# A change to a kernel

A Trainium2 kernel in raw Bass. Each change is traced through the code before it is run; then its result is given, and at the end why.

## The inputs

From the reference program:

~~~python
kernel_name = 'mk_flamingo_gated_d2_seqx_r4_9dbcd0'
~~~

The reference program's inputs, by name, type and shape:

~~~text
x: float32 [8, 512, 256]
ctx_1024: float32 [8, 512, 256]
g_xattn: float32 [2]
g_ffn: float32 [2]
L0_xattn_gamma_media: float32 [256]
L0_xattn_beta_media: float32 [256]
L0_xattn_gamma_lat: float32 [256]
L0_xattn_beta_lat: float32 [256]
L0_xattn_Wq: float32 [256, 1024]
L0_xattn_bq: float32 [1024]
L0_xattn_Wkv: float32 [256, 2048]
L0_xattn_bkv: float32 [2048]
L0_xattn_Wo: float32 [1024, 256]
L0_xattn_bo: float32 [256]
L0_ffn_Wg: float32 [256, 16]
L0_ffn_w1: float32 [16, 256, 1024]
L0_ffn_w2: float32 [16, 1024, 256]
L1_xattn_w_q: float32 [256, 256]
L1_xattn_w_k: float32 [256, 256]
L1_xattn_w_v: float32 [256, 256]
L1_xattn_w_o: float32 [256, 256]
L1_ffn_gate_w: float32 [8, 256]
L1_ffn_gate_bias: float32 [8]
L1_ffn_w1: float32 [8, 512, 256]
L1_ffn_w2: float32 [8, 256, 512]
L1_ffn_w3: float32 [8, 512, 256]
L1_ffn_sw1: float32 [512, 256]
L1_ffn_sw2: float32 [256, 512]
L1_ffn_sw3: float32 [512, 256]
~~~

## The kernel

This version passes the check below. Parts that the changes do not touch are left out, as marked.

~~~python
from contextlib import ExitStack
import numpy as np
import concourse.bass as bass
from concourse import mybir
ALU = mybir.AluOpType
ACT = mybir.ActivationFunctionType
AX = mybir.AxisListType
F32 = mybir.dt.float32
F32R = mybir.dt.float32r
I32 = mybir.dt.int32
P = 128
B, S, D = 8, 512, 256
TB = S // P
NT = B * TB
DC = D // P
BANK = 512
# ... lines 17 to 19 left out
KV0 = 2 * S
KT0 = KV0 // P
def mm3(pe, out, l_hi, l_lo, r_hi, r_lo, start, stop):
    pe.matmul(out, l_hi, r_hi, start=start, stop=False)
    pe.matmul(out, l_hi, r_lo, start=False, stop=False)
    return pe.matmul(out, l_lo, r_hi, start=False, stop=stop)
def known(v, value):
    return isinstance(v, int) and v == value
def flat(ap):
    n = len(ap.shape) - 1
    names = "abcd"[:n]
    return ap.rearrange(f"p {' '.join(names)} -> p ({' '.join(names)})") if n > 1 else ap
# ... lines 32 to 38 stand in the diff
        def sem(name):
            return ctx.enter_context(nc.semaphore("a_" + name))
        w_stage = sb("w_stage", [P, 2, 2, DC, DH0])
        wqk = [sb("wqk_hi", [P, 2, 2, DC, DH0], F32R), sb("wqk_lo", [P, 2, 2, DC, DH0], F32R)]
        wv = [sb("wv_hi", [P, DC, INNER], F32R), sb("wv_lo", [P, DC, INNER], F32R)]
        wo = [sb("wo_hi", [P, H0, D], F32R), sb("wo_lo", [P, H0, D], F32R)]
        cols = sb("cols", [P, 4, DC])
# ... lines 46 to 59 left out
        zero = sb("zero", [P, 1024])
# ... lines 61 to 71 left out
        pj = ctx.enter_context(nc.psum_tensor("a_pj", [P, 2, BANK], F32))
# ... lines 73 to 75 left out
        cleared = sem("cleared")
        w_load = [sem("w_load_A"), sem("w_load_B")]
# ... lines 78 to 82 left out
        set_up = sem("set_up")
# ... lines 84 to 94 left out
        max_done = sem("max_done")
# ... lines 96 to 121 left out
        def at(v4, i):
# ... lines 123 to 156 left out
        def _(sp):
            dma = nc.sync.dma_start
            with nc.allow_non_contiguous_dma(reason="columns of biases, once"):
                for i, a in enumerate((gm, bm, gl, bl)):
                    dma(cols[:, i, :], a.rearrange("(c p) -> p c", p=P)).then_inc(loaded, 16)
                dma(bias[:, :, 0], bq_d.rearrange("(h p) -> p h", p=P)).then_inc(loaded, 16)
                dma(bias[:, :, 1], bkv_d[0:INNER].rearrange("(h p) -> p h", p=P)).then_inc(loaded, 16)
                dma(bias[:, :, 2], bkv_d[INNER:].rearrange("(h p) -> p h", p=P)).then_inc(loaded, 16)
            dma(tbo[:], bo_d.rearrange("(o d) -> o d", o=1).to_broadcast([P, D])).then_inc(loaded, 16)
            dma(tg[:, 0:2], g_x.rearrange("(o d) -> o d", o=1).to_broadcast([P, 2])).then_inc(loaded, 16)
            dma(tg[:, 2:4], g_f.rearrange("(o d) -> o d", o=1).to_broadcast([P, 2])).then_inc(loaded, 16)
            dma(prob[:, 0:2, :], wv_v).then_inc(loaded, 16)
            dma(prob[:, 2:4, :].rearrange("p a (h n) -> p (a h) n", n=D), wo_v).then_inc(loaded, 16)
            def load_tokens(b):
                dma(x_in[:, 0:TB, :], at(cv, b)).then_inc(x_load, 16)
                dma(x_in[:, TB:, :], at(xv, b)).then_inc(x_load, 16)
            def load_w(n, h, par):
                dma(w_stage[:, par, 0], at(wq_v, h)).then_inc(w_load[par], 16)
                dma(w_stage[:, par, 1], at(wk_v, h)).then_inc(w_load[par], 16)
# ... lines 176 to 179 left out
            load_w(2, 2, 0)
            sp.wait_ge(w_split, 2)
            load_w(3, 3, 1)
            sp.wait_ge(set_up, 1)
# ... lines 184 to 189 stand in the diff
                    dma(at(x1v, b - 1), x_acc[:]).then_inc(stored, 16)
                last = known(b, B - 1)
                if not last:
                    sp.wait_ge(acc_init, b + 1)
# ... lines 194 to 200 left out
            batch(0)
            with sp.Fori(1, B - 1) as b:
                batch(b)
            batch(B - 1)
# ... lines 205 to 211 stand in the diff
            for i, value in enumerate((-0.5, EPS, DH0 ** -0.5, 0.0)):
                g.memset(consts[:, i:i + 1], value).then_inc(consts_set, 1)
            def const(i, shape):
                return consts[:, i:i + 1].to_broadcast(shape)
            def split_w(n, par, after):
                pool.wait_ge(w_load[par], after)
# ... lines 218 to 220 left out
                g.tensor_tensor(q, q, const(2, [P, DC * DH0]), ALU.mult).then_inc(w_step, 1)
# ... lines 222 to 225 left out
            def inverse_std(b):
# ... lines 227 to 230 left out
                g.tensor_tensor(vtmp[:], lat, lat, ALU.mult).then_inc(ln_step, 1)
                pool.wait_ge(ln_step, 5 * b + 2)
                g.tensor_tensor(vtmp[:], vtmp[:], flat(mv[:, TB:, 1:2]), ALU.mult).then_inc(ln_step, 1)
# ... lines 234 to 238 left out
                g.tensor_tensor(lat, lat, vtmp[:], ALU.mult).then_inc(rstd_ready, 1)
# ... lines 240 to 255 left out
        def _(act):
            a = nc.scalar.activation
            act.wait_ge(loaded, 16 * N_CONST)
            a(tg[:], tg[:], ACT.Tanh).then_inc(big_hi, 1)
            a(flat(wv[0][:]), flat(prob[:, 0:2, :]), ACT.Copy).then_inc(big_hi, 1)
            a(flat(wo[0][:]), flat(prob[:, 2:4, :]), ACT.Copy).then_inc(big_hi, 1)
            def use_bank(use, u, bank, n, par):
                kind, j = use
                src = pj[:, bank, :]
# ... lines 265 to 269 left out
                if kind == "qk":
                    i = min(j, 1)
                    a(qk_dst(0, j, 1 - par), src, ACT.Identity, bias=qk_bias[:, 1 - par, i:i + 1]).then_inc(hi_done, 1)
                elif kind == "v":
                    a(flat(v[0][:, 2 * j:2 * j + 2, :]), src, ACT.Copy).then_inc(hi_done, 1)
                elif kind == "pro":
                    c, half = j % 2, j // 2
                    a(kvT[0][:, c, half * S:(half + 1) * S], src, ACT.Identity,
                      bias=cols[:, 2 * half + 1, c:c + 1], scale=cols[:, 2 * half, c:c + 1]).then_inc(hi_done, 1)
                else:
                    a(inv_row[:], src, ACT.Copy).then_inc(inv_row_done, 1)
            def prob_high(n, qt):
                for half in range(2):
                    act.wait_ge(t_full, 8 * n + 2 * qt + half + 1)
                    a(pT[0][:, 4 * half:4 * half + 4, qt * P:(qt + 1) * P],
                      ps_t[:, half, :].rearrange("p (k q) -> p k q", k=4), ACT.Copy).then_inc(t_hi, 1)
            def exp(n, qt, par):
                act.wait_ge(max_done, 4 * n + qt + 1)
# ... lines 288 to 329 left out
        def _(dve):
            ve = nc.vector
            def lo(out, ps, hi_ap, bias_ap=None):
                if bias_ap is None:
                    return ve.tensor_tensor(out, ps, hi_ap.bitcast(F32), ALU.subtract)
                return ve.scalar_tensor_tensor(out, ps, bias_ap, hi_ap.bitcast(F32), ALU.add, ALU.subtract)
            def use_bank(use, u, k, bank, n, par, b):
                kind, j = use
                src = pj[:, bank, :]
# ... lines 339 to 342 left out
                if kind == "qk":
                    i = min(j, 1)
                    lo(qk_dst(1, j, 1 - par), src, qk_dst(0, j, 1 - par), qk_bias[:, 1 - par, i:i + 1]).then_inc(pj_out, 1)
                elif kind == "v":
                    lo(flat(v[1][:, 2 * j:2 * j + 2, :]), src, flat(v[0][:, 2 * j:2 * j + 2, :])).then_inc(pj_out, 1)
                elif kind == "pro":
                    c, half = j % 2, j // 2
                    ve.tensor_scalar(src, src, cols[:, 2 * half, c:c + 1],
                                     cols[:, 2 * half + 1, c:c + 1], ALU.mult, ALU.add).then_inc(affine_done, 1)
                    dve.wait_ge(affine_done, 4 * b + j + 1)
                    span = slice(half * S, (half + 1) * S)
                    lo(kvT[1][:, c, span], src, kvT[0][:, c, span]).then_inc(pj_out, 1)
                elif kind == "out":
# ... lines 356 to 358 left out
                    part = flat(x_acc[:, 2 * j:2 * j + 2, :])
                    ve.scalar_tensor_tensor(part, src, tg[:, 0:1], part, ALU.mult, ALU.add).then_inc(pj_out, 1)
                else:
                    dve.wait_ge(inv_row_done, n)
                    dve.wait_ge(pj_full, u + 2)
                    ve.tensor_tensor(o_norm[:], pj[:, 1 - bank, :], inv_row[:], ALU.mult).then_inc(pj_out, 2)
# ... lines 365 to 368 left out
            def prob_low(n, qt):
                for half in range(2):
                    dve.wait_ge(t_hi, 8 * n + 2 * qt + half + 1)
                    dst = pT[1][:, 4 * half:4 * half + 4, qt * P:(qt + 1) * P]
                    src = pT[0][:, 4 * half:4 * half + 4, qt * P:(qt + 1) * P]
                    lo(dst, ps_t[:, half, :].rearrange("p (k q) -> p k q", k=4), src).then_inc(t_out, 1)
# ... lines 375 to 473 left out
        def _(pe):
# ... lines 475 to 493 left out
            def use_bank(use, u, bank, n, par, b, hp, between=None):
                kind, j = use
                dst = pj[:, bank, :]
# ... lines 497 to 508 left out
                elif kind == "v":
                    for kt in (2 * j, 2 * j + 1):
                        for c in range(DC):
                            two = slice(hp * 256, hp * 256 + 256) if isinstance(hp, int) else bass.ds(hp * 256, 256)
# ... lines 513 to 515 left out
                elif kind == "pro":
                    c, half = j % 2, j // 2
# ... lines 518 to 612 left out
def normalise_and_score(nc, name, x_dram, wg_d, E, K, z, logits):
    with ExitStack() as ctx:
        def sb(n, shape, dt=F32):
            return ctx.enter_context(nc.sbuf_tensor(name + n, shape, dt))
        def sem(n):
            return ctx.enter_context(nc.semaphore(name + n))
# ... lines 619 to 630 left out
        def pairs(batch):
# ... lines 632 to 658 left out
        def _(pe):
            t_ = nc.tensor
# ... lines 661 to 683 left out
        def _(dve):
            ve = nc.vector
            def measure(b, i, par):
                dve.wait_ge(x_load[par], 16 * i + 16)
                if b >= 2:
                    dve.wait_ge(z_ready, TB * (b - 1))
                statistics(dve, ve, x[:, b], stats[:, par], mv[:, par], var[:, par], TB, b, bn_done, aggr_done, stats_ready)
# ... lines 691 to 738 left out
def layer0_route(nc, x1_dram, wg_d, K, tg, z, row_i, route_row, route_w):
    with ExitStack() as ctx:
        def sb(name, shape, dt=F32):
            return ctx.enter_context(nc.sbuf_tensor("r_" + name, shape, dt))
        def sem(name):
            return ctx.enter_context(nc.semaphore("r_" + name))
# ... lines 745 to 786 left out
def layer0_experts(nc, z, row_i, d_in, w1_d, w2_d, d_out, K):
    with ExitStack() as ctx:
        def sb(name, shape, dt=F32):
            return ctx.enter_context(nc.sbuf_tensor("e_" + name, shape, dt))
        def sem(name):
            return ctx.enter_context(nc.semaphore("e_" + name))
        def psum(name, banks):
            return ctx.enter_context(nc.psum_tensor("e_" + name, [P, banks, BANK], F32))
# ... lines 795 to 798 left out
        rows = sb("rows", [P, 2, CT0, D])
# ... lines 800 to 823 left out
        def _(sp):
            def load_w1(e, par):
                nc.sync.dma_start(w1_in[:, par], e_at(w1_v, e)).then_inc(w1_load[par], 16)
            def step(e, i, par):
# ... lines 828 to 832 left out
                nc.sync.dma_start(rows[:, par], e_at(in_v, e)).then_inc(row_load[par], 16)
# ... lines 834 to 864 left out
        def _(act):
            a = nc.scalar.activation
            def split_w1(e, i, par):
# ... lines 868 to 870 left out
                a(flat(w1[0][:, par]), flat(w1_in[:, par]), ACT.Copy).then_inc(w1_hi, 1)
            def split_w2(e, i, par):
# ... lines 873 to 875 left out
                a(flat(w2[0][:, par]), flat(w2_in[:, par]), ACT.Copy).then_inc(w2_hi, 1)
            def rows_hi(e, par):
                act.wait_ge(t_full, e + 1)
                a(flat(rT[0][:, par]), ps_t[:, 0, :], ACT.Copy).then_inc(t_hi, 1)
# ... lines 880 to 893 left out
        def _(dve):
# ... lines 895 to 903 left out
            def step(e, i, par):
                for j in range(HB):
                    dve.wait_ge(h_hi, HB * e + j + 1)
                    part = slice(2 * j, 2 * j + 2)
# ... lines 908 to 919 left out
        def _(pe):
            t_ = nc.tensor
# ... lines 922 to 961 left out
H1, DH1 = 16, 16
PAIRS = H1 // 2
KT1 = S // P
VW = 66
AHEAD = 4
STEPS = B * PAIRS
def layer1_attention(nc, x1_dram, ctx_d, wqT_d, wkT_d, wvT_d, woT_d, route_row, route_w, d_out, tg, x3_dram, qk_dram, K):
    with ExitStack() as ctx:
        def sb(name, shape, dt=F32):
            return ctx.enter_context(nc.sbuf_tensor("c_" + name, shape, dt))
        def sem(name):
            return ctx.enter_context(nc.semaphore("c_" + name))
        prob = sb("prob", [P, KT1, 2, S])
# ... lines 975 to 981 stand in the diff
        c_in = sb("c_in", [P, TB, D])
        stats, mv = sb("stats", [P, TB, 6]), sb("mv", [P, TB, 2])
        var, rstd = sb("var", [P, TB]), sb("rstd", [P, TB])
        cT = [sb("cT_hi", [P, DC, S], F32R), sb("cT_lo", [P, DC, S], F32R)]
        yT = [sb("yT_hi", [P, DC, S], F32R), sb("yT_lo", [P, DC, S], F32R)]
# ... lines 987 to 993 stand in the diff
        max_rows = [sb("max_hi", [4, 2, S], F32R), sb("max_lo", [4, 2, S], F32R)]
        pT = [sb("pT_hi", [P, KT1 - 1, 2, S], F32R), sb("pT_lo", [P, KT1 - 1, 2, S], F32R)]
        zero_col = sb("zero_col", [P, 1])
        o_raw = sb("o_raw", [VW, 2, S])
        o_inv, o_parts = sb("o_inv", [P, 2, TB, 2]), sb("o_parts", [P, 2, TB, 2, 2 * DH1])
        o_q = sb("o_q", [P, TB, D])
        oT = [sb("oT_hi", [P, DC, S], F32R), sb("oT_lo", [P, DC, S], F32R)]
        ps_m = ctx.enter_context(nc.psum_tensor("c_max", [P, 2, BANK], F32))
        ps_s = ctx.enter_context(nc.psum_tensor("c_scores", [P, 2, BANK], F32))
        ps_v = ctx.enter_context(nc.psum_tensor("c_values", [P, 2, BANK], F32))
        ps_x = ctx.enter_context(nc.psum_tensor("c_side", [P, 2, BANK], F32))
        w_load, w_hi, w_lo, set_up, cleared = (sem(n) for n in ("w_load", "w_hi", "w_lo", "set_up", "cleared"))
# ... lines 1006 to 1008 left out
        staged = sem("staged")
        rows_set = [sem(f"rows_set{i}") for i in range(4)]
        m_full, max_done = sem("m_full"), sem("max_done")
# ... lines 1012 to 1029 left out
        TURN = {name: j for j, name in enumerate(names)}
        HIGH = {name: j for j, name in enumerate(name for name in names if name[0] in ("ctx", "k", "v", "y", "q", "back", "max"))}
        def side(name):
            return ps_x[:, TURN[name] % 2, :]
        STAGED = {name: j for j, name in enumerate(name for name in names if name[0] in "qk")}
        def v_place(b, kt, part):
            window = v_cols[:, b % 2, kt]
            return bass.AP(tensor=window.tensor, offset=window.offset + DH1 * part, ap=[window.ap[0], [2 * VW, PAIRS], [VW + 2 * DH1, 2], [1, DH1]])
        def per_head(two_tiles, t):
# ... lines 1039 to 1044 stand in the diff
            dma = nc.sync.dma_start
            def load_x(b):
                dma(x[:, b % 4], xv[:, b]).then_inc(x_load, 16)
            def load_ctx(b):
                dma(c_in[:], cv[:, b]).then_inc(c_load, 16)
# ... lines 1050 to 1076 stand in the diff
                for odd in range(2):
                    for part in range(2):
                        at = 64 * odd + 32 + part
                        dma(q_rows[at:at + 1, pairs].bitcast(F32), max_rows[part][2 * odd:2 * odd + 2, g % 2].bitcast(F32)).then_inc(max_set[g % 2], 16)
# ... lines 1081 to 1091 stand in the diff
            keep("k", 1, 0)
            sp.wait_ge(x_full, TURN["ctx", 1, 0] + 1)
# ... lines 1094 to 1101 stand in the diff
            load_ctx(2)
            keep("k", 0, 1)
            keep("k", 1, 1)
            set_max(0)
            for b in range(B):
                more, soon = b + 1 < B, b + 2 < B
                if b:
                    set_rows(3, b)
                    if more:
                        keep("k", 1, b + 1)
                set_max(4 * b + 1)
                if more:
                    keep("q", 0, b + 1)
                    keep("q", 1, b + 1)
# ... lines 1116 to 1137 left out
        def _(pool):
# ... lines 1139 to 1144 left out
            def add_experts(b, t):
# ... lines 1146 to 1149 left out
                g.tensor_tensor(y[:, t], y[:, t], route_w[:, k:k + 1].to_broadcast([P, D]), ALU.mult).then_inc(weighed, 1)
                pool.wait_ge(weighed, k + 1)
                g.tensor_tensor(x[:, b % 4, t], x[:, b % 4, t], y[:, t], ALU.add).then_inc(x2_done, 1)
            def inverse_std(b):
# ... lines 1154 to 1156 left out
                g.tensor_tensor(rstd[:], var[:], K.neg_half[:].to_broadcast([P, TB]), ALU.pow).then_inc(rstd_ready, 1)
                pool.wait_ge(rstd_ready, b + 1)
                g.tensor_tensor(nb[:], flat(mv[:, :, 0:1]), rstd[:], ALU.mult).then_inc(scaled, 1)
                pool.wait_ge(scaled, b + 1)
                g.tensor_tensor(nb[:], zero_col[:].to_broadcast([P, TB]), nb[:], ALU.subtract).then_inc(negated, 1)
            def prob_low(n, kt):
                pool.wait_ge(hi_act, 3 * n + kt)
                g.tensor_tensor(flat(pT[1][:, kt - 1]), flat(prob[:, kt]), flat(pT[0][:, kt - 1]).bitcast(F32), ALU.subtract).then_inc(lo_pool, 1)
# ... lines 1165 to 1171 stand in the diff
            inverse_std(0)
            for t in range(TB):
                fetch(1, t)
            for t in range(TB):
                add_experts(1, t)
            inverse_std(1)
            for n in range(STEPS):
                b, s = n // PAIRS, n % PAIRS
# ... lines 1180 to 1193 left out
        def _(act):
            a = nc.scalar.activation
            def side_high(name, dst):
                act.wait_ge(x_full, TURN[name] + 1)
                a(dst, side(name), ACT.Copy).then_inc(x_hi, 1)
            def turn_high(kind, c, b):
                side_high((kind, c, b), (cT if kind == "ctx" else yT)[0][:, c])
# ... lines 1201 to 1207 stand in the diff
                    act.wait_ge(values_done, 3 * PAIRS * (b - 1))
                act.wait_ge(x_full, TURN["v", i, b] + 1)
                src = side(("v", i, b))
                a(v_place(b, 2 * i, 0), per_head(src, 0), ACT.Copy)
                a(v_place(b, 2 * i + 1, 0), per_head(src, 1), ACT.Copy).then_inc(x_hi, 1)
            def back_high(c, b):
                side_high(("back", c, b), oT[0][:, c])
            def max_high(g):
# ... lines 1216 to 1219 left out
                a(max_rows[0][:, g % 2], side(name)[0:4], ACT.Copy).then_inc(x_hi, 1)
            def normalise(b):
                act.wait_ge(negated, b + 1)
                for t in range(TB):
                    a(y[:, t], x[:, b % 4, t], ACT.Identity, bias=nb[:, t:t + 1], scale=rstd[:, t:t + 1]).then_inc(y_ready, 1)
# ... lines 1225 to 1231 left out
            def prob_high(n, kt):
# ... lines 1233 to 1235 left out
                a(flat(pT[0][:, kt - 1]), flat(prob[:, kt]), ACT.Copy).then_inc(hi_act, 1)
            def copy_sums(f):
                act.wait_ge(values_done, 3 * f + 3)
                if f >= 2:
# ... lines 1240 to 1253 stand in the diff
            turn_high("y", 0, 0)
            turn_high("y", 1, 0)
            project_high("q", 0, 0)
            project_high("q", 1, 0)
            turn_high("ctx", 0, 1)
            turn_high("ctx", 1, 1)
            project_high("k", 0, 1)
            project_high("k", 1, 1)
            max_high(0)
# ... lines 1263 to 1269 stand in the diff
                exp(n, 0)
                if n >= 2:
                    copy_sums(n - 2)
                if s == 5 and soon:
# ... lines 1274 to 1303 left out
        def _(dve):
            ve = nc.vector
            def lo(out, value, hi):
                return ve.tensor_tensor(out, value, hi.bitcast(F32), ALU.subtract)
            def turn_low(kind, c, b):
                name = (kind, c, b)
                dve.wait_ge(x_hi, HIGH[name] + 1)
                both = cT if kind == "ctx" else yT
                lo(both[1][:, c], side(name), both[0][:, c]).then_inc(x_out, 1)
            def project_low(kind, c, b):
                name = (kind, c, b)
                dve.wait_ge(x_hi, HIGH[name] + 1)
                lo(stage[:, 1], side(name), stage[:, 0]).then_inc(x_out, 1)
            def value_low(i, b):
                dve.wait_ge(x_hi, HIGH["v", i, b] + 1)
                src = side(("v", i, b))
                lo(v_place(b, 2 * i, 1), per_head(src, 0), v_place(b, 2 * i, 0))
                lo(v_place(b, 2 * i + 1, 1), per_head(src, 1), v_place(b, 2 * i + 1, 0)).then_inc(x_out, 1)
            def back_low(c, b):
                name = ("back", c, b)
                dve.wait_ge(x_hi, HIGH[name] + 1)
                lo(oT[1][:, c], side(name), oT[0][:, c]).then_inc(x_out, 1)
            def maximum(n, qt):
                g = n // 2
                dve.wait_ge(m_full, TB * n + qt + 1)
# ... lines 1329 to 1335 stand in the diff
                lo(max_rows[1][:, g % 2], side(name)[0:4], max_rows[0][:, g % 2]).then_inc(x_out, 1)
            def finish(i, b):
                f = 8 * b + i
                name = ("fin", i, b)
                src = turned(side(name))
                dve.wait_ge(x_full, TURN[name] + 1)
                ve.reciprocal(o_inv[:, i % 2], src[:, :, 64:66]).then_inc(fin_step, 1)
                dve.wait_ge(fin_step, 2 * f + 1)
                inverse = o_inv[:, i % 2].rearrange("p t (h o) -> p t h o", o=1).to_broadcast([P, TB, 2, 2 * DH1])
                ve.tensor_tensor(o_parts[:, i % 2], src[:, :, 0:64].rearrange("p t (h e) -> p t h e", h=2), inverse, ALU.mult).then_inc(fin_step, 1)
                dve.wait_ge(fin_step, 2 * f + 2)
                parts = o_parts[:, i % 2].rearrange("p t h (s d) -> p t h d s", s=2)
                ve.tensor_reduce(o_q[:, :, 32 * i:32 * i + 32].rearrange("p t (h d) -> p t h d", h=2), parts, AX.X, ALU.add).then_inc(x_out, 1)
            def project_out(i, b):
                name = ("out", i, b)
                dve.wait_ge(x_full, TURN[name] + 1)
                part = flat(x[:, b % 4, 2 * i:2 * i + 2])
                ve.scalar_tensor_tensor(part, side(name), tg[:, 1:2], part, ALU.mult, ALU.add).then_inc(x_out, 1)
            def measure(b):
# ... lines 1355 to 1380 stand in the diff
            turn_low("y", 1, 0)
            project_low("q", 0, 0)
            project_low("q", 1, 0)
# ... lines 1384 to 1393 left out
            measure(1)
# ... lines 1395 to 1441 left out
        def _(pe):
            t_ = nc.tensor
# ... lines 1444 to 1447 left out
            def turn(kind, c, b):
                src = c_in if kind == "ctx" else y
# ... lines 1450 to 1453 left out
                dst = side_bank((kind, c, b))
                for t in range(TB):
                    last = t_.transpose(dst[:, t * P:(t + 1) * P], src[:, t, c * P:(c + 1) * P], K.ident[:])
                last.then_inc(x_full, 1)
            def project(kind, c, b, some=range(DC)):
                both = yT if kind == "q" else cT
                if 0 in some:
                    pe.wait_ge(x_out, TURN["y" if kind == "q" else "ctx", 1, b] + 1)
                    side_bank((kind, c, b))
# ... lines 1463 to 1469 stand in the diff
                if 0 in some:
                    pe.wait_ge(x_out, TURN["ctx", 1, b] + 1)
                    side_bank(("v", i, b))
                dst = side(("v", i, b))
# ... lines 1474 to 1480 stand in the diff
            def turn_maxima(g):
                pe.wait_ge(max_done, 8 * g + 8)
                dst = side_bank(("max", g % 4, g // 4))
                for t in range(TB):
                    last = t_.transpose(dst[0:4, t * P:(t + 1) * P], neg_max[:, g % 2, t], K.ident[:])
                last.then_inc(x_full, 1)
            def turn_sums(i, b):
                pe.wait_ge(o_copied, 8 * b + i + 1)
                dst = turned(side_bank(("fin", i, b)))
                for t in range(TB):
                    last = t_.transpose(dst[:, t], o_raw[:, i % 2, t * P:(t + 1) * P], K.ident[0:VW, 0:VW])
                last.then_inc(x_full, 1)
            def turn_back(c, b):
                pe.wait_ge(x_out, TURN["fin", 4 * c + 3, b] + 1)
                dst = side_bank(("back", c, b))
                for t in range(TB):
                    last = t_.transpose(dst[:, t * P:(t + 1) * P], o_q[:, t, c * P:(c + 1) * P], K.ident[:])
                last.then_inc(x_full, 1)
            def project_out(i, b, some=range(2)):
# ... lines 1500 to 1502 left out
                dst = side(("out", i, b))
                for t in some:
                    rows = slice((2 * i + t) * P, (2 * i + t + 1) * P)
                    for c in range(DC):
                        last = mm3(t_, dst[:, t * D:(t + 1) * D], oT[0][:, c, rows], oT[1][:, c, rows], w_o[0][:, c], w_o[1][:, c],
                                   c == 0, c == DC - 1)
                if 1 in some:
                    last.then_inc(x_full, 1)
# ... lines 1511 to 1522 stand in the diff
                if n % 2 == 0 and kt == 0:
                    pe.wait_ge(max_set[g % 2], 64 * (g // 2) + 64)
                if KT1 * n + kt:
                    pe.wait_ge(exp_done, KT1 * n + kt)
                for odd in range(2):
                    rows = slice(64 * odd, 64 * odd + 64)
                    last = t_.matmul(ps_s[:, odd], k_rows[rows, p, kt * P:(kt + 1) * P], q_rows[rows, p], start=True, stop=True)
                last.then_inc(s_full, 1)
            def window(n, kt, odd):
                h = 2 * (n % PAIRS) + odd
                return v_cols[:, n // PAIRS % 2, kt, VW * h:VW * h + VW]
            def first_values(n):
                if n % PAIRS == 0:
                    pe.wait_ge(x_out, TURN["v", 1, n // PAIRS] + 1)
# ... lines 1537 to 1539 left out
                for odd in range(2):
                    last = t_.matmul(ps_v[0:VW, n % 2], window(n, 0, odd).bitcast(F32), prob[:, 0, odd], start=odd == 0, stop=False)
                last.then_inc(first_done, 1)
            def values(n, kt):
                pe.wait_ge(lo_pool, 3 * n + kt)
                for odd in range(2):
                    for part in range(2):
                        last = t_.matmul(ps_v[0:VW, n % 2], window(n, kt, odd), pT[part][:, kt - 1, odd],
                                         start=False, stop=kt == KT1 - 1 and odd == 1 and part == 1)
# ... lines 1549 to 1555 stand in the diff
            project_values(1, 0)
            turn("y", 0, 0)
            turn("y", 1, 0)
            project("q", 0, 0)
# ... lines 1560 to 1568 left out
            for n in range(2, AHEAD):
# ... lines 1570 to 1630 left out
TOP = 2
# ... lines 1632 to 1635 left out
def layer1_gate(nc, x3_dram, wg_d, bias_d, K, tg, z, rows, weight, tile_expert):
    with ExitStack() as ctx:
        def sb(name, shape, dt=F32):
            return ctx.enter_context(nc.sbuf_tensor("g_" + name, shape, dt))
        def sem(name):
            return ctx.enter_context(nc.semaphore("g_" + name))
        J = B * S // R1
        gate_bias = sb("gate_bias", [P, E1])
        logits, rel, ex, scores, biased, first, one, two, both, a, b, picked = (sb(n, [P, NT, E1]) for n in (
# ... lines 1645 to 1660 left out
        def _(sp):
            nc.sync.dma_start(gate_bias[:], bias_d.rearrange("(o d) -> o d", o=1).to_broadcast([P, E1])).then_inc(loaded, 16)
# ... lines 1663 to 1667 left out
        def _(pe):
            pe.wait_ge(chosen_ready, 1)
            nc.tensor.matmul(ps_c[:, 0:NT * E1], K.before[:], flat(both[:]), start=True, stop=True)
            nc.tensor.matmul(ps_n[:, 0:NT * E1], K.ones[:], flat(both[:]), start=True, stop=True).then_inc(counted, 1)
        @block.vector
        def _(dve):
# ... lines 1674 to 1692 left out
            ve.tensor_tensor(both[:], one[:], two[:], ALU.add).then_inc(chosen_ready, 1)
# ... lines 1694 to 1716 left out
def layer1_experts(nc, K, x3_dram, w1_d, w3_d, w2_d, shared, z, rows, tile_expert, tg, rows_in, rows_out):
    with ExitStack() as ctx:
        def sb(name, shape, dt=F32):
            return ctx.enter_context(nc.sbuf_tensor("m_" + name, shape, dt))
        def sem(name):
            return ctx.enter_context(nc.semaphore("m_" + name))
        WN = DC * F1
        w_in = sb("w_in", [P, 3, WN])
        w = [sb("w_hi", [P, 2, 3, WN], F32R), sb("w_lo", [P, 2, 3, WN], F32R)]
# ... lines 1726 to 1736 left out
        w_load, w_hi, w_lo = sem("w_load"), sem("w_hi"), sem("w_lo")
# ... lines 1738 to 1761 left out
        def _(sp):
            dma = nc.sync.dma_start
            def load(j, src):
                dma(w_in[:, j].rearrange("p (c f) -> p c f", c=src.shape[1]), src).then_inc(w2_load if j == 2 else w_load, 16)
            def step(n):
                m = weights_of(n)
                j = n - (B - 1)
                at = slice(j, j + 1) if isinstance(j, int) else bass.ds(j, 1)
# ... lines 1770 to 1780 left out
            def store(n):
                sp.wait_ge(o_out, n + 1)
                if isinstance(n, int) and n < B:
                    dst = xv[:, n]
                else:
                    dst = out_v[:, n - B] if isinstance(n, int) else pick4(out_v, n - B)
# ... lines 1787 to 1867 left out
        def _(dve):
            ve = nc.vector
            def lo(out, value, hi):
                return ve.tensor_tensor(out, value, hi.bitcast(F32), ALU.subtract)
# ... lines 1872 to 1878 left out
            def result(n):
                dve.wait_ge(o_full, n + 1)
                if isinstance(n, int) and n < B:
# ... lines 1882 to 1884 left out
                    ve.scalar_tensor_tensor(flat(res[:]), flat(ps_o[:]), tg[:, 3:4], flat(x[:]), ALU.mult, ALU.add).then_inc(o_out, 1)
# ... lines 1886 to 1888 left out
            def step(n, par):
                for f in range(FT1):
# ... lines 1891 to 1893 left out
                    ve.tensor_tensor(hT[0][:, par, f], act_h[:, f % 2], ps_h[:, f % 2, 1], ALU.mult).then_inc(g_ready, 1)
                    if not known(n, 0) or f >= 2:
                        dve.wait_ge(h_out, FT1 * n + f - 1)
                    ve.tensor_tensor(g[:, f % 2], act_h[:, f % 2], ps_h[:, f % 2, 1], ALU.mult).then_inc(g_ready, 1)
# ... lines 1898 to 1915 left out
        def _(pe):
            t_ = nc.tensor
            def first_products(n, par, slot):
                m = weights_of(n)
                pe.wait_ge(w_lo, 2 * m + 2)
# ... lines 1921 to 1941 left out
            def turn_rows(n):
                if isinstance(n, int) and n < B:
                    src = z[:, TB * n:TB * n + TB]
                else:
                    src = row_in
# ... lines 1947 to 1968 left out
def layer1_gather(nc, x3_dram, rows, weight, rows_out, out_dram):
    with ExitStack() as ctx:
        def sb(name, shape, dt=F32):
            return ctx.enter_context(nc.sbuf_tensor("f_" + name, shape, dt))
        def sem(name):
            return ctx.enter_context(nc.semaphore("f_" + name))
        acc = sb("acc", [P, NT, D])
        parts = sb("parts", [P, NT, TOP, D])
# ... lines 1977 to 1990 left out
        def _(pool):
            def wait(b):
                pool.wait_ge(fetched[b % 2], 16 * TB * TOP * (b // 2 + 1))
            for t in range(NT):
                if t % TB == 0 and t >= 2 * TB:
                    wait(t // TB - 2)
                for c in range(TOP):
                    nc.gpsimd.indirect_dma_start(parts[:, t, c, :], None, rows_out, bass.IndirectOffsetOnAxis(ap=rows[:, c, t:t + 1], axis=0)).then_inc(fetched[t // TB % 2], 16)
# ... lines 1999 to 2001 left out
        def _(dve):
            dve.wait_ge(x_load, 16 * B)
            for t in range(NT):
                if t % TB == 0:
                    dve.wait_ge(fetched[t // TB % 2], 16 * TB * TOP * (t // TB // 2 + 1))
                for c in range(TOP):
                    if c:
                        dve.wait_ge(added, TOP * t + c)
                    nc.vector.scalar_tensor_tensor(acc[:, t, :], parts[:, t, c, :], weight[:, c, t:t + 1], acc[:, t, :],
                                                   ALU.mult, ALU.add).then_inc(added, 1)
class Constants:
    def __init__(self, nc, ctx):
        def sb(name, shape, dt=F32):
            return ctx.enter_context(nc.sbuf_tensor("k_" + name, shape, dt))
        self.ident = sb("ident", [P, P])
        self.ident_r = sb("ident_r", [P, P], F32R)
        self.ones = sb("ones", [P, P])
        self.before = sb("before", [P, P])
# ... lines 2020 to 2023 left out
    def fill(self, nc, ctx):
        step = ctx.enter_context(nc.semaphore("k_step"))
        with nc.Block() as block:
            @block.gpsimd
            def _(pool):
                g = nc.gpsimd
                g.memset(self.ident[:], 0.0).then_inc(step, 1)
                g.memset(self.ones[:], 1.0).then_inc(step, 1)
# ... lines 2032 to 2035 left out
                g.affine_select(out=self.ident[:], in_=self.ident[:], compare_op=ALU.not_equal, fill=1.0, base=0,
# ... lines 2037 to 2041 left out
                g.tensor_copy(self.ident_r[:], self.ident[:]).then_inc(step, 1)
                pool.wait_ge(step, 9)
def flamingo(nc, t_in, out):
    with ExitStack() as ctx:
        def dram(name, shape):
            return nc.dram_tensor(name, shape, F32).ap()
        K = Constants(nc, ctx)
        tg = ctx.enter_context(nc.sbuf_tensor("tg", [P, 4], F32))
# ... lines 2050 to 2061 stand in the diff
            with ExitStack() as normalised:
                z = normalised.enter_context(nc.sbuf_tensor("z0", [P, NT, D], F32))
                row_i = normalised.enter_context(nc.sbuf_tensor("row_i", [P, NT], I32))
                layer0_route(nc, x1, t_in["L0_ffn_Wg"], K, tg, z, row_i, route_row, route_w)
                layer0_experts(nc, z, row_i, rows0_in, t_in["L0_ffn_w1"], t_in["L0_ffn_w2"], rows0_out, K)
            layer1_attention(nc, x1, t_in["ctx_1024"], t_in["L1_xattn_w_q"], t_in["L1_xattn_w_k"], t_in["L1_xattn_w_v"],
                             t_in["L1_xattn_w_o"], route_row, route_w, rows0_out, tg, x3, qk, K)
        rows = ctx.enter_context(nc.sbuf_tensor("rows", [P, TOP, NT], I32))
        weight = ctx.enter_context(nc.sbuf_tensor("weight", [P, TOP, NT], F32))
        tile_expert = ctx.enter_context(nc.sbuf_tensor("tile_expert", [P, NR], I32))
        with ExitStack() as normalised:
            z = normalised.enter_context(nc.sbuf_tensor("z", [P, NT, D], F32))
            layer1_gate(nc, x3, t_in["L1_ffn_gate_w"], t_in["L1_ffn_gate_bias"], K, tg, z, rows, weight, tile_expert)
            layer1_experts(nc, K, x3, t_in["L1_ffn_w1"], t_in["L1_ffn_w3"], t_in["L1_ffn_w2"],
                           (t_in["L1_ffn_sw1"], t_in["L1_ffn_sw3"], t_in["L1_ffn_sw2"]), z, rows, tile_expert, tg, rows1_in, rows1_out)
        layer1_gather(nc, x3, rows, weight, rows1_out, out)
def kernel(**inputs):
# ... lines 2079 to 2086 left out
    t_in = {k: nc.dram_tensor(k + "_in", v.shape, mybir.dt.from_np(v.dtype), kind="ExternalInput").ap() for k, v in arrays.items()}
# ... lines 2088 to 2091 left out
~~~

## The check

Each version is built for the chip and then run in the instruction-level simulator with its race detector on. The run must end, and the outputs must be finite and agree with the reference within bounds. A version can fail by a data race, a semaphore race, a deadlock, NaN or inf, wrong values, a read of memory that it has not written, or a refusal by the build. The simulator fills memory that was never written with NaN and refuses most reads of bytes that still belong to an earlier tile. The race detector takes semaphore waits and drains, with what follows from them, as order. Queue order serves between TensorE's matmuls and transposes, except in the row-tile case below; on another engine it does not order a compute instruction's write after an earlier compute instruction's read, whatever the distance. It also counts as data races, when nothing orders them, two engines on one PSUM bank and 32-partition quadrant, reads included; two matmuls from different row tiles of one tiling mode into one bank and quadrant; and two Pool instructions in which different Q7 cores both read or both write the same 16 partitions, the cores being counted from each operand's start partition. A wait on an engine's compute instruction covers its earlier compute instructions. Most reads of SBUF or PSUM bytes last written under another tensor's name are refused, padding included.

## Change 1, to the kernel above

~~~diff
--- before.py
+++ after.py
@@ -32,7 +32,8 @@
 def pick(ap, i):
     one = ap[:, i:i + 1] if isinstance(i, int) else ap[:, bass.ds(i, 1)]
     return one.rearrange("p o n -> p (o n)")
-def layer0_attention(nc, t_in, ident, tg, x1_dram, tables):
+def layer0_attention(nc, t_in, K, tg, x1_dram, tables, qk_dram):
+    ident = K.ident
     with ExitStack() as ctx:
         def sb(name, shape, dt=F32):
             return ctx.enter_context(nc.sbuf_tensor("a_" + name, shape, dt))
@@ -184,6 +185,13 @@
             for table in tables:
                 wide = table.rearrange("(p k r) d -> p k (r d)", p=P, r=1024 // D)
                 dma(wide, zero[:].rearrange("p (o n) -> p o n", o=1).to_broadcast([P, wide.shape[1], 1024])).then_inc(cleared, 16)
+            for par in range(2):
+                for c in range(DC):
+                    for empty in (32, 96):
+                        q_none = qk_dram[par, 0, c, empty:empty + 16].rearrange("r (j k) n -> r j (k n)", k=2)
+                        dma(q_none, zero[0:16].rearrange("p (o n) -> p o n", o=1).to_broadcast([16, 2, 1024])).then_inc(cleared, 16)
+                        k_ones = qk_dram[par, 1, c, empty:empty + 16].rearrange("r j (k n) -> r (j k) n", n=P)
+                        dma(k_ones, K.ones[0:16].rearrange("p (o n) -> p o n", o=1).to_broadcast([16, 16, P])).then_inc(cleared, 16)
             def batch(b):
                 if not known(b, 0):
                     sp.wait_ge(pj_out, pj_start(b, 0) + 11)
@@ -205,7 +213,7 @@
             sp.wait_ge(pj_out, pj_start(B - 1, 3) + 17)
             dma(x1v[:, B - 1], x_acc[:]).then_inc(stored, 16)
             sp.wait_ge(stored, 16 * B)
-            sp.wait_ge(cleared, 16 * len(tables))
+            sp.wait_ge(cleared, 16 * len(tables) + 256)
         @block.gpsimd
         def _(pool):
             g = nc.gpsimd
@@ -975,7 +983,8 @@
         spare = prob[:].rearrange("p k o n -> p (k o) n")
         w_in = spare[:, 0:3].rearrange("p a (c n) -> p a c n", c=DC)
         wo_in = spare[:, 3].rearrange("p (c n) -> p c n", c=DC)
-        w_qkv = [sb("w_hi", [P, 3, DC, D], F32R), sb("w_lo", [P, 3, DC, D], F32R)]
+        w_qk = [sb("wqk_hi", [P, 2, DC, D], F32R), sb("wqk_lo", [P, 2, DC, D], F32R)]
+        w_v = [sb("wv_hi", [P, DC, D], F32R), sb("wv_lo", [P, DC, D], F32R)]
         w_o = [sb("wo_hi", [P, DC, D], F32R), sb("wo_lo", [P, DC, D], F32R)]
         x = sb("x", [P, 4, TB, D])
         y = sb("y", [P, TB, D])
@@ -987,7 +996,6 @@
         stage = sb("stage", [P, 2, S], F32R)
         q_rows = sb("q_rows", [P, PAIRS, S], F32R)
         k_rows = sb("k_rows", [P, PAIRS, S], F32R)
-        none = sb("none", [2, S])
         v_cols = sb("v_cols", [P, 2, KT1, PAIRS * 2 * VW], F32R)
         neg_max = sb("neg_max", [P, 2, TB, 4])
         nb = sb("nb", [P, TB])
@@ -1039,6 +1047,12 @@
             return two_tiles[:, t * D:(t + 1) * D].rearrange("p (j b d) -> p j b d", b=2, d=DH1)
         def turned(ap):
             return ap.rearrange("p (t c) -> p t c", c=P)[:, :, 0:VW]
+        def by_row(kind, odd):
+            return w_in[:, kind].rearrange("p c (h j o d) -> p (c h) o d j", h=2, o=2, d=DH1)[:, :, odd]
+        def by_column(w, kind, odd):
+            return w[:, kind].rearrange("p c (h o d j) -> p (c h) o d j", h=2, o=2, d=DH1)[:, :, odd]
+        def max_bank(n, qt):
+            return ps_v if n < AHEAD and qt % 2 else ps_m
         block = ctx.enter_context(nc.Block())
         @block.sync
         def _(sp):
@@ -1050,27 +1064,20 @@
             def keep(kind, c, b):
                 sp.wait_ge(x_out, TURN[kind, c, b] + 1)
                 if b >= 2:
-                    sp.wait_ge(rows_set[2 * c], 224 * (b - 1))
-                    sp.wait_ge(rows_set[2 * c + 1], 224 * (b - 1))
-                dst = qk_dram[b % 2, kind == "k", c].rearrange("a p n -> p a n")
-                dma(dst, stage[:].bitcast(F32)).then_inc(staged, 16)
+                    sp.wait_ge(rows_set[2 * c], 32 * (b - 1))
+                    sp.wait_ge(rows_set[2 * c + 1], 32 * (b - 1))
+                rows = qk_dram[b % 2, kind == "k", c].rearrange("(o s d) j n -> o (d j) s n", o=2, s=4)
+                for odd in range(2):
+                    half = stage[64 * odd:64 * odd + 64].bitcast(F32)
+                    dma(rows[odd][:, 0:4:3] if kind == "k" else rows[odd][:, 0:2], half).then_inc(staged, 16)
+                    dma(rows[odd][:, 1] if kind == "k" else rows[odd][:, 3], half[:, 0]).then_inc(staged, 16)
             def set_rows(quarter, b):
-                c, at_dim = quarter // 2, 64 * (quarter % 2)
-                pairs = slice(2 * quarter, 2 * quarter + 2)
+                c, pairs = quarter // 2, slice(2 * (quarter % 2), 2 * (quarter % 2) + 2)
                 if b:
                     sp.wait_ge(s_full, KT1 * (PAIRS * (b - 1) + 2 * quarter + 2))
-                else:
-                    sp.wait_ge(cleared, 3)
-                sp.wait_ge(staged, 16 * (max(STAGED["q", c, b], STAGED["k", c, b]) + 1))
-                for odd in range(2):
-                    at = 64 * odd
-                    for kind, parts in ((0, (0, 1, None, 0)), (1, (0, 0, None, 1))):
-                        dst = (k_rows if kind else q_rows)[:, pairs].bitcast(F32)
-                        for slot, part in enumerate(parts):
-                            if part is not None:
-                                src = qk_dram[b % 2, kind, c, part, at_dim:at_dim + 64].rearrange("(j o d) n -> o d j n", o=2, d=DH1)[odd]
-                                dma(dst[at + 16 * slot:at + 16 * slot + 16], src).then_inc(rows_set[quarter], 16)
-                    dma(q_rows[at + 32:at + 34, pairs].bitcast(F32), none[:].rearrange("p (o n) -> p o n", o=1).to_broadcast([2, 2, S])).then_inc(rows_set[quarter], 16)
+                sp.wait_ge(staged, 64 * (max(STAGED["q", c, b], STAGED["k", c, b]) + 1))
+                for kind, rows in enumerate((q_rows, k_rows)):
+                    dma(rows[:, 2 * quarter:2 * quarter + 2].bitcast(F32), qk_dram[b % 2, kind, c][:, pairs]).then_inc(rows_set[quarter], 16)
             def set_max(g):
                 sp.wait_ge(x_out, TURN["max", g % 4, g // 4] + 1)
                 pairs = slice(2 * (g % 4), 2 * (g % 4) + 2)
@@ -1081,11 +1088,11 @@
             def store(b):
                 sp.wait_ge(x_out, TURN["out", 1, b] + 1)
                 dma(x3v[:, b], x[:, b % 4]).then_inc(stored, 16)
+            load_x(0)
             load_ctx(0)
             for i, w in enumerate((wqT_d, wkT_d, wvT_d)):
                 dma(w_in[:, i], w.rearrange("(c p) n -> p c n", p=P)).then_inc(w_load, 16)
             dma(wo_in, woT_d.rearrange("(c p) n -> p c n", p=P)).then_inc(w_load, 16)
-            load_x(0)
             load_x(1)
             load_x(2)
             keep("k", 0, 0)
@@ -1094,8 +1101,8 @@
             load_ctx(1)
             keep("q", 0, 0)
             set_rows(0, 0)
+            keep("q", 1, 0)
             set_rows(1, 0)
-            keep("q", 1, 0)
             set_rows(2, 0)
             set_rows(3, 0)
             sp.wait_ge(x_full, TURN["ctx", 1, 1] + 1)
@@ -1165,7 +1172,6 @@
             for t in range(TB):
                 fetch(0, t)
             g.memset(zero_col[:], 0.0).then_inc(zeroed, 1)
-            g.memset(q_rows[:].bitcast(F32), 0.0).then_inc(cleared, 1)
             pool.wait_ge(zeroed, 1)
             for t in range(TB):
                 add_experts(0, t)
@@ -1201,7 +1207,7 @@
             def project_high(kind, c, b):
                 name = (kind, c, b)
                 if STAGED[name]:
-                    act.wait_ge(staged, 16 * STAGED[name])
+                    act.wait_ge(staged, 64 * STAGED[name])
                 side_high(name, stage[:, 0])
             def value_high(i, b):
                 if b >= 2:
@@ -1240,14 +1246,16 @@
                     act.wait_ge(x_full, TURN["fin", (f - 2) % PAIRS, (f - 2) // PAIRS] + 1)
                 a(o_raw[:, f % 2], ps_v[0:VW, f % 2, :], ACT.Copy).then_inc(o_copied, 1)
             act.wait_ge(w_load, 64)
-            act.wait_ge(set_up, 1)
-            a(flat(w_qkv[0][:]), flat(w_in), ACT.Copy).then_inc(w_hi, 1)
+            for kind in range(2):
+                for odd in range(2):
+                    a(by_column(w_qk[0], kind, odd), by_row(kind, odd), ACT.Copy, scale=DH1 ** -0.5 if kind else 1.0).then_inc(w_hi, 1)
+            a(flat(w_v[0][:]), flat(w_in[:, 2]), ACT.Copy).then_inc(w_hi, 1)
             a(flat(w_o[0][:]), flat(wo_in), ACT.Copy).then_inc(w_hi, 1)
             turn_high("ctx", 0, 0)
             turn_high("ctx", 1, 0)
             project_high("k", 0, 0)
             project_high("k", 1, 0)
-            act.wait_ge(cleared, 3)
+            act.wait_ge(cleared, 1)
             value_high(0, 0)
             value_high(1, 0)
             normalise(0)
@@ -1263,7 +1271,7 @@
             normalise(1)
             turn_high("y", 0, 1)
             turn_high("y", 1, 1)
-            act.wait_ge(w_lo, 2)
+            act.wait_ge(w_lo, 6)
             for n in range(STEPS):
                 b, s = n // PAIRS, n % PAIRS
                 more, soon = b + 1 < B, b + 2 < B
@@ -1329,7 +1337,7 @@
                 if n % 2 == 0 and qt == 0 and g >= 2:
                     dve.wait_ge(x_full, TURN["max", (g - 2) % 4, (g - 2) // 4] + 1)
                 two = neg_max[:, g % 2, qt].rearrange("p (o j) -> p o j", j=2)[:, :, n % 2]
-                ve.tensor_reduce(two, ps_m[:], AX.X, ALU.max, negate=True).then_inc(max_done, 1)
+                ve.tensor_reduce(two, max_bank(n, qt)[:], AX.X, ALU.max, negate=True).then_inc(max_done, 1)
             def max_low(g):
                 name = ("max", g % 4, g // 4)
                 dve.wait_ge(x_hi, HIGH[name] + 1)
@@ -1355,26 +1363,28 @@
                 dve.wait_ge(x2_done, TB * b + TB)
                 statistics(dve, ve, x[:, b % 4], stats, mv, var, TB, b, bn_done, aggr_done, stats_ready)
             ones = v_cols[:].bitcast(F32).rearrange("p a k (j w) -> p (a k j) w", w=2 * VW)
-            dve.wait_ge(w_load, 64)
-            ve.tensor_scalar(flat(w_in[:, 1]), flat(w_in[:, 1]), DH1 ** -0.5, None, ALU.mult).then_inc(set_up, 1)
             ve.memset(v_cols[:].bitcast(F32), 0.0).then_inc(set_up, 1)
-            for at in (32, 96):
-                ve.memset(k_rows[at:at + 16].bitcast(F32), 0.0).then_inc(set_up, 1)
-            ve.memset(none[:], 0.0).then_inc(set_up, 1)
-            dve.wait_ge(set_up, 5)
+            dve.wait_ge(set_up, 1)
             ve.memset(ones[:, :, 64:65], 1.0)
             ve.memset(ones[:, :, 2 * VW - 1:2 * VW], 1.0).then_inc(cleared, 1)
-            ve.memset(k_rows[32:34].bitcast(F32), 1.0)
-            ve.memset(k_rows[96:98].bitcast(F32), 1.0).then_inc(cleared, 1)
-            dve.wait_ge(w_hi, 1)
-            lo(flat(w_qkv[1][:]), flat(w_in), flat(w_qkv[0][:])).then_inc(w_lo, 1)
-            dve.wait_ge(w_hi, 2)
+            for kind in range(2):
+                for odd in range(2):
+                    dve.wait_ge(w_hi, 2 * kind + odd + 1)
+                    high, low = by_column(w_qk[0], kind, odd), by_column(w_qk[1], kind, odd)
+                    if kind:
+                        scaled_row = by_row(kind, odd)
+                        ve.tensor_scalar(scaled_row, scaled_row, DH1 ** -0.5, None, ALU.mult).then_inc(set_up, 1)
+                        dve.wait_ge(set_up, odd + 2)
+                    lo(low, by_row(kind, odd), high).then_inc(w_lo, 1)
+            dve.wait_ge(w_hi, 5)
+            lo(flat(w_v[1][:]), flat(w_in[:, 2]), flat(w_v[0][:])).then_inc(w_lo, 1)
+            dve.wait_ge(w_hi, 6)
             lo(flat(w_o[1][:]), flat(wo_in), flat(w_o[0][:])).then_inc(w_lo, 1)
             turn_low("ctx", 0, 0)
             turn_low("ctx", 1, 0)
+            measure(0)
             project_low("k", 0, 0)
             project_low("k", 1, 0)
-            measure(0)
             value_low(0, 0)
             value_low(1, 0)
             turn_low("y", 0, 0)
@@ -1463,7 +1473,7 @@
                 dst = side((kind, c, b))
                 w, cols = "qk".index(kind), slice(c * P, (c + 1) * P)
                 for i in some:
-                    last = mm3(t_, dst, w_qkv[0][:, w, i, cols], w_qkv[1][:, w, i, cols], both[0][:, i], both[1][:, i], i == 0, i == DC - 1)
+                    last = mm3(t_, dst, w_qk[0][:, w, i, cols], w_qk[1][:, w, i, cols], both[0][:, i], both[1][:, i], i == 0, i == DC - 1)
                 if DC - 1 in some:
                     last.then_inc(x_full, 1)
             def project_values(i, b, some=range(2)):
@@ -1474,7 +1484,7 @@
                 for t in some:
                     rows = slice((2 * i + t) * P, (2 * i + t + 1) * P)
                     for c in range(DC):
-                        last = mm3(t_, dst[:, t * D:(t + 1) * D], cT[0][:, c, rows], cT[1][:, c, rows], w_qkv[0][:, 2, c], w_qkv[1][:, 2, c],
+                        last = mm3(t_, dst[:, t * D:(t + 1) * D], cT[0][:, c, rows], cT[1][:, c, rows], w_v[0][:, c], w_v[1][:, c],
                                    c == 0, c == DC - 1)
                 if 1 in some:
                     last.then_inc(x_full, 1)
@@ -1511,12 +1521,13 @@
             def for_maximum(n, qt):
                 p = n % PAIRS
                 if p % 2 == 0 and qt == 0:
-                    pe.wait_ge(rows_set[p // 2], 224 * (n // PAIRS + 1))
-                if TB * n + qt:
-                    pe.wait_ge(max_done, TB * n + qt)
+                    pe.wait_ge(rows_set[p // 2], 32 * (n // PAIRS + 1))
+                behind = TB * n + qt - (n < AHEAD)
+                if behind > 0:
+                    pe.wait_ge(max_done, behind)
                 for odd in range(2):
                     rows = slice(64 * odd, 64 * odd + 64)
-                    last = t_.matmul(ps_m[:, odd], q_rows[rows, p, qt * P:(qt + 1) * P], k_rows[rows, p], start=True, stop=True)
+                    last = t_.matmul(max_bank(n, qt)[:, odd], q_rows[rows, p, qt * P:(qt + 1) * P], k_rows[rows, p], start=True, stop=True)
                 last.then_inc(m_full, 1)
             def scores(n, kt):
                 p, g = n % PAIRS, n // 2
@@ -1549,7 +1560,7 @@
                 last.then_inc(values_done, 1)
             turn("ctx", 0, 0)
             turn("ctx", 1, 0)
-            pe.wait_ge(w_lo, 2)
+            pe.wait_ge(w_lo, 5)
             project("k", 0, 0)
             project("k", 1, 0)
             project_values(0, 0)
@@ -2050,12 +2061,12 @@
         x1, x3 = dram("x1_dram", (B, S, D)), dram("x3_dram", (B, S, D))
         rows0_in, rows0_out = dram("rows0_in_dram", (E0 * C0, D)), dram("rows0_out_dram", (E0 * C0, D))
         rows1_in, rows1_out = dram("rows1_in_dram", (NR * R1, D)), dram("rows1_out_dram", (NR * R1, D))
-        qk = dram("qk_dram", (2, 2, DC, 2, P, S))
+        qk = dram("qk_dram", (2, 2, DC, P, 4, S))
         K.fill(nc, ctx)
         layer0_attention(nc, tuple(t_in[n] for n in (
             "x", "ctx_1024", "g_xattn", "g_ffn", "L0_xattn_gamma_media", "L0_xattn_beta_media", "L0_xattn_gamma_lat",
             "L0_xattn_beta_lat", "L0_xattn_Wq", "L0_xattn_bq", "L0_xattn_Wkv", "L0_xattn_bkv", "L0_xattn_Wo", "L0_xattn_bo")),
-            K.ident, tg, x1, (rows0_in, rows1_in))
+            K, tg, x1, (rows0_in, rows1_in), qk)
         with ExitStack() as routed:
             route_row = routed.enter_context(nc.sbuf_tensor("route_row", [P, NT], I32))
             route_w = routed.enter_context(nc.sbuf_tensor("route_w", [P, NT], F32))
~~~

### Trace

**Step 1. Inventory, in diff order.**
- `layer0_attention` takes `K` and `qk_dram`; `ident = K.ident`.
- Layer 0 SP gains 16 DMAs into `qk_dram` from `zero` and `K.ones`, on `cleared`.
- The final wait on `cleared` grows by 256.
- `w_qkv` becomes `w_qk` plus `w_v`; `none` goes.
- New views `by_row`, `by_column`, and `max_bank` (`ps_v` or `ps_m`).
- `keep` issues four DMAs (64 on `staged`); `set_rows` issues two (32 on `rows_set`).
- `load_x(0)` moves first; `keep("q", 1, 0)` moves before `set_rows(1, 0)`.
- Pool's `q_rows` memset goes. ACT waits `64 * STAGED`, makes six `w_hi`, and waits `cleared` 1 and `w_lo` 6.
- DVE: maxima come from `max_bank`, the setup is rewritten, `measure(0)` moves up.
- PE: new weight names, `rows_set` 32, `behind`, `w_lo` 5.
- `qk` becomes (2, 2, DC, P, 4, S) and is passed to layer 0.

**Step 2. Layer 0 fills.** `qk_dram[par, 0, c, 32:48]` is [16, 4, 512]. The view with k=2 is [16, 2, 1024], matching `zero[0:16]` broadcast. The ones view is [16, 16, 128], matching `K.ones[0:16]`. Both merges are contiguous. The count is 2·2·2·2 = 16 DMAs, 256 in all; with two tables the total is 288, and the wait asks for 288. `zero` is covered by `sp.wait_ge(set_up, 1)`, while `K.ones` was filled in an earlier block. A later reuse of `zero` would sit in unseen lines.

**Step 3. Row layout.** `rows` is "(o s d) j n -> o (d j) s n" with d=16. The d stride is 4·512 and j's is 512, so (d j) merges to 64 rows. `half` is [64, 2, 512]. For k, `0:4:3` names slots 0 and 3, receiving hi and lo, and slot 1 receives hi. For q, slots 0 and 1 receive hi and lo, slot 3 hi. The old parts were q (0, 1, None, 0) and k (0, 0, None, 1): identical. Slot 2 is rows 32..47 and 96..111, exactly those that layer 0 fills for both parities, kinds and chunks. Every byte read by `set_rows` thus has a writer.

**Step 4. Is the head permutation consistent?** Source column is h·128 + j·32 + o·16 + d; destination is h·128 + o·64 + d·4 + j. The projection with `cols` of chunk c puts row o·64 + d·4 + j on that partition of `stage`, which is the (d j) order of `keep`. `pairs` takes j = 2·(quarter % 2) and the next, so pair 4c + j lands at `2 * quarter`. It agrees for quarter 0 and quarter 3 (c=1, j=2..3, pairs 6..7). Operands have three free dimensions.

**Step 5. Ones over 16 rows.** Formerly only rows 32:34 and 96:98 of k were ones. Now rows 34..47 are ones too, against q rows that are zero in DRAM; `set_max` writes only 32, 33, 96, 97. Their products are zero. For b ≥ 1 the q load brings fresh zeros for rows 32 and 33, replacing `none`.

**Step 6. Weight splitting.** ACT waits `w_load` 64 and increments `w_hi` to 4 for q/k, 5 for v, 6 for o. DVE waits 1, 2, 3, 4, 5, 6. For k, ACT's `scale` gives round(0.25·w). DVE scales in place after `w_hi` 3 (odd 0), then waits `set_up` 2: memset 1 plus scale 1. For odd 1, `set_up` 3. Could DVE's write at odd 0 meet ACT's read at odd 1? They interleave in blocks of 16 elements and share none. DVE's lost wait on `w_load` follows through `w_hi`. Scaling by 0.25 is exact, so the low part is right.

**Step 7. PE waits `w_lo` 5, not 6.** Who orders the low part of `w_o`? DVE issues it before `turn_low("ctx", 0, 0)`, and `project("k", 0, 0)` waits `x_out` for ctx 1, which covers earlier DVE work, itself behind `w_hi` 6. ACT waits `w_lo` 6 before `exp` overwrites `prob`, the home of `w_in`.

**Step 8. `cleared` in layer 1.** Only DVE's last ones memset increments it now; ACT asks for 1. SP's wait of 3 is gone along with the memsets it guarded, since q_rows and k_rows are first written by DMA.

**Step 9. `staged`.** Names k0, k1, q0, q1 are 0..3. `set_rows(0, 0)` waits 192, with exactly three keeps issued. `keep("q", 1, 0)` needs `x_out` of q1, which needs ACT's wait of 192, already issued: no cycle. `set_rows(1, 0)` asks 192 again, already seen. In later batches each keep follows, through `x_out`, ACT's wait on all earlier keeps, so no partial mix of increments satisfies a wait.

**Step 10. `rows_set`.** Two DMAs make 32 per batch. PE waits 32 at b=0, 64 at b=1, 256 at b=7. `keep` at b=2 waits 32. A newer `set_rows` was issued only after `s_full`, which follows PE's wait for the older count. DRAM reuse is safe. `set_max` follows maxima that followed those loads, and the next load waits `s_full` for pair 2·quarter + 1.

**Step 11. Moved calls.** `measure(0)` waits `x2_done`, produced by Pool from x and fetched rows, independent of k. Its new place before `project_low` only delays k; no cycle.

**Step 12. Maxima in two tensors.** For n < 4, index i = 4n + qt uses `ps_v` when odd. i=0 and i=1 wait for nothing; i=2 waits `max_done` 1, so maximum 0 has left `ps_m`; i=15 waits 14, so maximum 13 has left `ps_v`. At i=16 the wait is 16 and the target `ps_m`. For n < 4 writer and reader are always in different banks, and the two row tiles write different banks.

**Step 13. When does `first_values(0)` take `ps_v`?** It must follow maximum 15, reading `ps_v`. `for_maximum(3, 3)` gives only 14. The rest of PE's order and lines 1537 to 1539 are left out. Visible ties: `scores(0, 0)` waits `max_set`, behind `max_low(0)`; ACT's first `exp` comes after `normalise(1)`, behind DVE's `measure(1)`. If DVE takes its sixteen maxima before `measure(1)`, the exp behind the values' `prob` operand orders it. `for_maximum(4, 0)` would also, if issued first. The printed lines do not show DVE's order fully.

**Step 14. Weighing.** No certain fault emerged. The riskiest new access is the odd maxima in `ps_v`. Their mutual order is closed by `pe.wait_ge(max_done, behind)`; their handover to the values is plausible but partly unseen. If that fails, it would be a PSUM race. The forecast is a pass.

Verdict before the run: it passes the check (chance of passing: 77 in 100).

### Result

The version passed the check. It also gave the right result on a Trainium2 chip.

## Why change 1 passed

A near version deadlocked:

~~~text
DeadlockException: Deadlock detected!
simulate(): machine quiescent with 56 timeline(s) still parked — deadlock:
  core 0 I-10535: parked on SemWait { wait: SyncWait { sync_type: semaphore, id: 188, ant_name: Some("c_x_full"), wait_mode: sem_ge_imm, wait_value: Some(15), wait_reg: None }, receive_overhead_ns: 8 }
  core 0 I-12477: parked on SemWait { wait: SyncWait { sync_type: semaphore, id: 196, ant_name: Some("c_m_full"), wait_mode: sem_ge_imm, wait_value: Some(1), wait_reg: None }, receive_overhead_ns: 7 }
[cut]
~~~

From that version to this one:

~~~diff
--- before.py
+++ after.py
@@ -1522,5 +1522,5 @@
                 p = n % PAIRS
                 if p % 2 == 0 and qt == 0:
-                    pe.wait_ge(rows_set[p // 2], 224 * (n // PAIRS + 1))
+                    pe.wait_ge(rows_set[p // 2], 32 * (n // PAIRS + 1))
                 behind = TB * n + qt - (n < AHEAD)
                 if behind > 0:
~~~

The place that could most easily break is the count on `rows_set`. `set_rows` formerly issued fourteen DMAs per quarter: three parts for each of two kinds and two halves, plus two of zeros, so 14 × 16 = 224. It now issues one for `q_rows` and one for `k_rows`, which adds 32. The PE wait must shrink with it, and `pe.wait_ge(rows_set[p // 2], 32 * (n // PAIRS + 1))` does. `keep` asks for `32 * (b - 1)`, the same unit.

The near version keeps 224 in `for_maximum`. At n = 0, qt = 0 only `set_rows(0, 0)` can have added to `rows_set[0]`, so it stops at 32. The next load of that quarter, at b = 1, first waits `s_full` for 4 × 2 = 8, and those scores come from PE, which is parked. PE never issues the first maximum matmuls, so `m_full` never reaches 1. The message shows exactly that wait, `c_m_full` value 1, likely DVE's first `maximum`. The wait for `c_x_full` value 15 is likely on a later side product that PE also owes. The PE wait itself is not among the printed lines of the message.

The deciding rule comes from the code: a wait must not exceed what can be incremented before it.

The trace in hindsight. The forecast was right. Step 10 decided the place that the near version breaks: two DMAs make 32 per batch, and PE asks for 32, 64 and at last 256. Recounted, these hold, as do 192 for the third keep and `behind` of 1 at i = 2 and 14 at i = 15.

Step 13 rested partly on left-out lines and left open how the odd maxima hand over `ps_v` to the values; step 14 ranked that as the riskiest access rather than the load count. The pass settles that doubt for the simulator, and the chip run gave the right result. Step 9 used an order of staged names whose definition is left out.

To carry over. When a change merges several DMAs that feed one semaphore, recount the increments per round and check every wait on it, on every engine, against the new unit. Then check that the first wait can be met before the waiter's own later work is needed.
